# Patch embedding, causal attention and a top-2 mixture of eight experts

A Trainium2 kernel in raw Bass, and a series of changes to it. Each change is traced through the code, then its result is given.

The kernel embeds 64 images as 22 tiles of 108 tokens, runs normalised causal attention, and sends each token to two of eight experts. Each engine runs its own instruction list, and hand-placed semaphores order them. The normalised rows lie in `RB`, a view of `REG`; SP stores the 12 early tiles to `xfull` and `xrows` and the other ten to `xrows`. GpSimd then gathers 128 rows per expert step into four `XR` slots, which lie over the first columns of `REG`: 13 steps in the first pass and 30 in the second. The tensor engine transposes and multiplies these rows, the vector engine splits and gates the results, and GpSimd scatters them to `yrows`.

## The inputs

The reference program's inputs, by name, type and shape:

~~~text
x: float32 [64, 3, 96, 96]
L0_tok_W: float32 [768, 192]
L0_attn_W_attn: float32 [576, 192]
L0_attn_b_attn: float32 [576]
L0_attn_W_o: float32 [192, 192]
L0_attn_b_o: float32 [192]
L0_ffn_router_w: float32 [8, 192]
L0_ffn_w1: float32 [8, 192, 768]
L0_ffn_b1: float32 [8, 768]
L0_ffn_w2: float32 [8, 768, 192]
L0_ffn_b2: float32 [8, 192]
~~~

## The kernel

This version passes the check below. Parts that the changes do not touch are left out, as marked.

~~~python
from contextlib import ExitStack
import numpy as np
import concourse.bass as bass
from concourse import mybir
F32 = mybir.dt.float32
F16 = mybir.dt.float16
BF16 = mybir.dt.bfloat16
U32 = mybir.dt.uint32
ALU = mybir.AluOpType
ACT = mybir.ActivationFunctionType
AX = mybir.AxisListType
B, CIN, IMG, PATCH = 64, 3, 96, 16
SIDE = IMG // PATCH
T = SIDE * SIDE
C, HEADS = 192, 12
HD = C // HEADS
E, F = 8, 768
DTOK = CIN * PATCH * PATCH
KT = DTOK // 128
TI = 3
TT = TI * T
NT = -(-B // TI)
HC = C // 2
HCP = 112
CA, CB = 128, C - 128
CX = CB + 2
HH = HEADS // 2
GH = 3
NG = HEADS // GH
KEYS = GH * T
GC = GH * HD
VD = HD + 1
VG = NG * VD
WQKV = 2 * C + GH * VG
FC = F // 128
LAST = B * T - (NT - 1) * TT
TOPK = 2
ST_ = 128
NS = TOPK * B * T // ST_ + E - 1
GAP, SECOND, ROW = C, C + 1, C + 2
SPARE = NS * ST_
EARLY = 12
FULL = -(-(EARLY * TT * TOPK - E * (ST_ - 1)) // ST_)
TILES = [(0, EARLY), (EARLY, NT)]
COUNTED = [EARLY, NT]
STEPS = [FULL, NS - FULL]
OUTSIDE = 8192.0
CODED = 2048 // TT
CODES = 2 * TOPK
S_X, S_W = 2.0 ** 8, 2.0 ** 10
S_XW = S_X * S_W
S_Q, S_V, S_P, S_G = 2.0 ** 6, 2.0 ** 8, 2.0 ** 12, 2.0 ** 6
EPS = 1e-5
PRODUCTS = [(0, 0), (0, 1), (1, 0)]
LAST_COLUMN = 2 * 127
LOW_A = C + CB
BLOCKS = (0, LOW_A, CA)
HIGH_A, LOWER_A, BOTH_B, HIGH_B_ONES = range(4)
UP_PRODUCTS = [(0, 0, HIGH_A), (0, 0, LOWER_A), (1, 0, HIGH_A), (0, 1, BOTH_B), (1, 1, HIGH_B_ONES)]
ROUTER_PRODUCTS = UP_PRODUCTS[:4] + [(1, 1, BOTH_B)]
LOADED = 8
FETCHED = 7
def need(engine, signal, count):
    if count > 0:
        engine.wait_ge(signal, count)
def build(nc, xt, wtok, wqkv, wo, wr, b1, w1, w2, idf, idh, selq, causal, kmask, eid,
          before, tileno, iota, codes, spare, real, hrows, xfull, xrows, yrows, out):
    ds = bass.ds
    ctx = ExitStack()
    with ctx:
        def sb(name, shape, dt=F32):
            return ctx.enter_context(nc.sbuf_tensor(name, shape, dt))
        def sem(name):
            return ctx.enter_context(nc.semaphore(name))
        HS = sb("H", [128, NT * C])
        H = HS[0:TT, :]
        XRING, VRING, XSLOTS, WSLOTS = 4, 4, 8, 3
        XN = sb("XN", [128, XRING * 4 * TT], F16)
# ... lines 79 to 82 left out
        ST = sb("ST", [TT, 2 * NT * 6])
        MEAN, VAR, DM, LNV, HV, RS = [sb(n, [TT, 2 * NT]) for n in ("MEAN", "VAR", "DM", "LNV", "HV", "RS")]
        SCALE = sb("SCALE", [128, 1])
        EPSV = sb("EPSV", [TT, 1])
        ONE = sb("ONE", [2, 128], F16)
        IDF = sb("IDF", [128, 128])
        IDH = sb("IDH", [128, 128], F16)
        SELQ = sb("SELQ", [T, 128], BF16)
        CAUS = sb("CAUS", [T, T], BF16)
        KM = sb("KM", [HC, 2])
        EID = sb("EID", [TT, E])
        WA = [sb(f"WA{p}", [HC + 1, 2 * WQKV], F16) for p in "hl"]
        WO = [sb(f"WO{p}", [HC + 1, 2 * C], F16) for p in "hl"]
        WR = [sb(f"WR{p}", [128, 2 * E], F16) for p in "hl"]
        WSTG = sb("WSTG", [128, WSLOTS * F])
        XW = KT * TT
        REG = sb("REG", [128, NT * ROW + TOPK * NT * E + NT * E // 2 + 8 * NT + 2 * EARLY * E + FULL * (E - 1)])
        XHL = REG[:, 4 * XW:6 * XW].bitcast(F16)
        XS = [REG[:, n * XW:(n + 1) * XW] for n in range(4)]
        XS += [W1[1][:, 2 * (E * F - n * XW):2 * (E * F - (n - 1) * XW)].bitcast(F32) for n in range(XSLOTS - 4, 0, -1)]
        RB = REG[0:TT, 0:NT * ROW]
        RBH = RB.bitcast(F16)
        KROW = 2 * 2 * TT
        KBR = sb("KBR", [128, 1500])
        KB = KBR[0:HC, 0:2 * KROW]
        WT = [W2[0][:, E * W2E - (2 - p) * KT * C:E * W2E - (1 - p) * KT * C] for p in range(2)]
        cut = [0]
        def after(cols):
            cut[0] += cols
            return KBR[:, cut[0] - cols:cut[0]]
        I32 = mybir.dt.int32
        YO = [after(C) for _ in range(2)]
        EXPF, EXPI, LATE, FOUND, ANY, ISFIRST, UNUSED, TWICE, SOURCE, TARGET = [[None, None] for _ in range(10)]
# ... lines 116 to 121 left out
        LATE, UNUSED = after(TOPK * STEPS[1]), after(STEPS[1])
        cut[0] = 2 * KROW
        dispatch(0)
        BEFORE = after(64).bitcast(F16)[0:TT]
        ONES = after(64).bitcast(F16)[0:TT]
        IOTA = after(64).bitcast(F16)[0:TT]
        TILENO, CODE, SPAREROW, REAL = after(NS), after(TOPK * NT)[0:TT], after(NS), after(1)[0:TT]
        GATE = after(NS)
        SUMS = after(4 * 2 * E)
        CUM = [[SUMS[:, (2 * p + n) * 2 * E:(2 * p + n + 1) * 2 * E] for n in range(2)] for p in range(2)]
        LIMIT = [after(2 * E) for _ in range(2)]
        PASS = [after(2 * E), None]
        TAKEN, SHIFT = after(E), after(E)
        CNTI = [after(E).bitcast(I32) for _ in range(2)]
        DW = TI * (TT + T)
        PTR = sb("PTR", [128, 2 * NG * DW])
        PT = [PTR[0:KEYS, p * NG * DW:(p + 1) * NG * DW].bitcast(F16) for p in range(2)]
        SMALL = [(wtok, WT, 128, KT * C), (wqkv, WA, HC + 1, 2 * WQKV), (wo, WO, HC + 1, 2 * C), (wr, WR, 128, 2 * E),
# ... lines 140 to 146 left out
        G = WSTG[:, 0:2 * F]
        GP = [PTR[:, p * NG * DW:p * NG * DW + F].bitcast(F16) for p in range(2)]
        XRS = 4
        XR = [REG[:, n * ROW:(n + 1) * ROW] for n in range(XRS)]
# ... lines 151 to 155 left out
        XF = [sb(f"XF{n}", [TT, 2 * C]) for n in (1, 2)]
        XP = sb("XP", [TT, 2 * 2 * C], F16)
        QMX = sb("QM", [128, 2 * 2 * DW])
        QM = QMX[0:HC, :]
        YM = QMX[:, 0:4 * ST_].bitcast(F16)
        VP = sb("VP", [TT, VRING * GH * 2 * VG], F16)
        VB = sb("VB", [KEYS, VRING * TI * GH * 2 * VG], F16)
        LG = sb("LG", [TT, NT * E])
        MX = sb("MX", [TT, 2 * HEADS])
        PR = sb("PR", [TT, 2 * HEADS * T])
        RD = sb("RD", [TT, 2 * HEADS])
        YF = sb("YF", [TT, 2 * C])
        YP = sb("YP", [TT, 2 * 2 * C], F16)
        YT = sb("YT", [128, 2 * 4 * ST_], F16)
        XT = sb("XT", [128, 2 * 3 * TT], F16)
        reached = [NT * ROW]
        def beside(cols):
            reached[0] += cols
            return REG[:, reached[0] - cols:reached[0]]
        OH = beside(TOPK * NT * E)[0:TT]
        CHOSEN = beside(NT * E // 2).bitcast(F16)[0:TT]
        RT = beside(8 * NT)[0:TT]
        room = beside(2 * EARLY * E + FULL * (E - 1))
        SAME, REST = room[0:TT, 0:EARLY * E], room[0:TT, EARLY * E:2 * EARLY * E]
        PASSED = [room[:, 2 * EARLY * E:], room[:, 0:STEPS[1] * (E - 1)]]
        OWN = [XF[0][:, 0:TOPK * EARLY * E], WSTG[0:TT, 2 * F:2 * F + TOPK * NT * E]]
        SLOTS, BEYOND = [[XF[0][:, (TOPK + n) * EARLY * E:(TOPK + n + 1) * EARLY * E],
                          WSTG[0:TT, 2 * F + (TOPK + n) * NT * E:2 * F + (TOPK + n + 1) * NT * E]] for n in range(2)]
        SLOTF, HIGH, LOW, SLOTI, BITS = [[room[0:TT, n * TOPK * EARLY:(n + 1) * TOPK * EARLY], PR[:, n * TOPK * NT:(n + 1) * TOPK * NT]]
                                         for n in range(5)]
        SLOTI, BITS = [[ap.bitcast(U32) for ap in aps] for aps in (SLOTI, BITS)]
        LOW[1] = LOW[1][:, 0:TOPK * (NT - EARLY)]
        AT_HIGH = [XP[:, 0:TOPK * EARLY * (STEPS[0] + 1)], VB[0:TT, 0:TOPK * NT * (STEPS[1] + 1)]]
        later = (NT - EARLY) * ST_ // 2
        AT_LOW = [[XN[0:TT, 0:EARLY * ST_], VP[:, 0:EARLY * ST_]],
                  [PTR[0:TT, k * NG * DW + NG * DW // 2:k * NG * DW + NG * DW // 2 + later].bitcast(F16) for k in range(TOPK)]]
        PSA = ctx.enter_context(nc.psum_tensor("PSA", [128, 8 * 512], F32))
        def bank(n, rows, cols, dt=F32):
            v = PSA[0:rows, n * 512:(n + 1) * 512]
            return (v.bitcast(dt) if dt != F32 else v)[:, 0:cols]
        const_in, consts_set = sem("const_in"), sem("consts_set")
        raw_in = [sem(f"raw_in{n}") for n in range(len(SMALL))]
        small_hi, small_lo = sem("small_hi"), sem("small_lo")
        x_in = [sem(f"x_in{n}") for n in range(XSLOTS)]
        xh_done, xl_done, emb_mm, h_done = [sem(n) for n in ("xh_done", "xl_done", "emb_mm", "h_done")]
        st_done, st2_done, mv_done, ln_done, rs_done = [sem(n) for n in ("st_done", "st2_done", "mv_done", "ln_done", "rs_done")]
        n1_row, n1_hi, n1_lo, n1_mm, n1_done = [sem(f"norm1_{n}") for n in ("row", "hi", "lo", "mm", "done")]
        n2_row, n2_hi, n2_lo, n2_mm, n2_done = [sem(f"norm2_{n}") for n in ("row", "hi", "lo", "mm", "done")]
        qk_mm, v_mm = sem("qk_mm"), sem("v_mm")
        qh_done, kh_done, vh_done, vl_done = sem("qh_done"), sem("kh_done"), sem("vh_done"), sem("vl_done")
        v_in = [sem(f"v_in{n}") for n in range(2)]
        s_mm, mx_done, sub_done, p_done = sem("s_mm"), sem("mx_done"), sem("sub_done"), sem("p_done")
        pt_mm, pth_done, ptl_done = sem("pt_mm"), sem("pth_done"), sem("ptl_done")
        o_mm, rd_done, yf_done, yh_done, yl_done = [sem(n) for n in ("o_mm", "rd_done", "yf_done", "yh_done", "yl_done")]
        yt_mm, yt_done, op_mm, h2_done = [sem(n) for n in ("yt_mm", "yt_done", "op_mm", "h2_done")]
        r_mm, lg_done, mi_done = sem("r_mm"), sem("lg_done"), sem("mi_done")
        route, gap_exp = [[sem(f"{n}{p}") for p in range(2)] for n in ("route", "gap_exp")]
        h_stored, h_in = sem("h_stored"), sem("h_in")
        w_in = [sem(f"w_in{n}") for n in range(WSLOTS)]
        w_hi, w_lo = sem("w_hi"), sem("w_lo")
        bias_in = sem("bias_in")
        later_in, ones_set, rows_kept = sem("later_in"), sem("ones_set"), sem("rows_kept")
        rows_stored, rank_mm, count, named, table_mm, table, high_placed, low_placed, coded = [
            [sem(f"{n}{p}") for p in range(2)]
            for n in ("rows_stored", "rank_mm", "count", "named", "table_mm", "table", "high_placed", "low_placed", "coded")]
        rows_in = [sem(f"rows_in{n}") for n in range(XRS)]
        gate_done, xr_mm, xt_done = sem("gate_done"), sem("xr_mm"), sem("xt_done")
        up_mm, gelu_done, gh_done, gl_done, down_mm, y_done = [sem(n) for n in ("up_mm", "gelu_done", "gh_done", "gl_done", "down_mm", "y_done")]
        y_stored = [sem(f"y_stored{u}") for u in range(2)]
        parts_in, summed, out_stored = [sem(f"parts_in{n}") for n in range(len(BATCHES))], sem("summed"), sem("out_stored")
        CONSTS = [(IDF, idf), (IDH, idh), (SELQ, selq), (CAUS, causal), (KM, kmask), (EID, eid)]
        LATER = [(REAL, real), (BEFORE, before), (TILENO, tileno), (IOTA, iota), (CODE, codes), (SPAREROW, spare)]
        CHOICE = [13, 14]
        GATES = [n + 4 for n in CHOICE]
        FILLS = 12
        V_IN = 16 * TI * GH
        RELOADS = 6
        READY = [(3, 6), (5, 10)]
        LOADS = [n for p in range(2) for n in range(p * FULL, FULL + p * STEPS[1], LOADED)]
        block = ctx.enter_context(nc.Block())
        def xhl(u, p):
            return XHL[:, (2 * u + p) * XW:(2 * u + p + 1) * XW]
        def htile(t):
            return H[:, ds(t * C, C)]
        def xn(t, p, c):
            at = (t % XRING * 4 + 2 * p + c) * TT
            return XN[0:HC + 1, at:at + TT]
        def diag(buf, u, n):
            return buf[:, u * n * DW:(u + 1) * n * DW].rearrange("p (b q) -> p b q", q=TT + T)[:, :, 0:T]
        def keys(t, odd):
            at = t % 2 * KROW + odd * 2 * TT
            return KB[:, at:at + 2 * TT]
        def key_pairs(t, c, b, r):
            at = t % 2 * KROW
            pairs = KB[r * 32:(r + 1) * 32, at:at + 4 * TT].rearrange("p (o c k) -> p o c k", o=2, c=2)
            return pairs[:, :, c, b * T:(b + 1) * T]
        def score_banks():
            return PSA[0:TT, 2 * 512:5 * 512].rearrange("p (r k) -> p r k", r=3)[:, :, 0:4 * T].rearrange("p r (h k) -> p r h k", h=4)
        def values(t):
            at = t % VRING * GH * 2 * VG
            return VP[:, at:at + GH * 2 * VG].rearrange("p (h s r) -> p h s r", h=GH, s=2)
        def value_blocks(t):
            at = t % VRING * TI * GH * 2 * VG
            return VB[:, at:at + TI * GH * 2 * VG].rearrange("p (b h s g d) -> p b h s g d", b=TI, h=GH, s=2, g=NG)
        def heads(ap):
            return ap.rearrange("p (r h k) -> p r h k", r=3, h=4)
        def two(buf, t, cols):
            return buf[:, t % 2 * cols:(t % 2 + 1) * cols]
        def rows2(t, at, cols):
            return RBH[:, t * 2 * ROW + at:t * 2 * ROW + at + cols]
        PIECES = 2 * E
        PROJ, ROUT = 208, 448
# ... lines 268 to 273 left out
        def pieces(i):
            return range(max(0, 3 * (i + 2) // 2), min(2 * PIECES, 3 * (i + 3) // 2))
        FIRST_NORM, GROUP, DRAIN = 8, 4, 3
        EMBEDDED = {11: -6, 13: -5, 15: -4, 17: -3, 19: -2, 21: -1}
        def has(t):
            return 0 <= t < NT
        def norm2_at(i):
            at = {t: t + 5 for t in range(NT)}
            at.update({t: NT - 1 + (t - (NT - 6)) // 2 for t in range(NT - 6, NT)})
            return [t for t in range(NT) if at[t] == i]
        def norm2_upto(i):
            return sum(len(norm2_at(j - 1)) for j in range(i + 1))
        def group_end(t):
            return has(t) and (t % GROUP == GROUP - 1 or t == NT - 1)
        def group(t):
            return 2 + t // GROUP
        NORMS = [(0, FIRST_NORM), (FIRST_NORM, NT)]
        NORMS += [(NT + t, NT + min(t + GROUP, NT)) for t in range(0, NT, GROUP)]
        def up_biases(p):
            return W1[1][CB + p:CB + p + 1, :].rearrange("p (e c f) -> p e c f", e=E, c=2)[:, :, 1, :]
        def down_biases(p, row):
            return W2[p][row:row + 1, :].rearrange("p (e c) -> p e c", e=E)[:, :, FC * C:]
        def at_low(p, k):
            return AT_LOW[p][k].rearrange("p (n c) -> p n c", c=ST_)
        def at_high(p):
            return AT_HIGH[p].rearrange("p (n c) -> p n c", c=STEPS[p] + 1)[:, :, 0:STEPS[p]]
        def part(s):
            return (0, s) if s < FULL else (1, s - FULL)
        def entry(table, s):
            p, n = part(s)
            return table[p][:, n:n + 1]
        def counts_at(p):
            return bank(7 if p else 1, ST_, E)
        def ranks_at(p):
            return bank(6, TT, NT * E) if p else bank(1, TT, 64 + EARLY * E)[:, 64:]
        def sums_at(p):
            return bank(7, ST_, CODES * STEPS[1]) if p else bank(1, ST_, 256 + TOPK * STEPS[0])[:, 256:]
        def upto(t):
            return max(0, min(t, NT))
        @block.sync
        def _(sp):
            def patches(t):
                sp.dma_start(XS[t % XSLOTS], xt[t]).then_inc(x_in[t % XSLOTS], 16)
            def values_in(t):
                need(sp, vl_done, t + 2)
                need(sp, o_mm, t - 2)
                ring = t % VRING
                for b in range(TI):
                    for h in range(GH):
                        src = VP[b * T:(b + 1) * T, :].rearrange("p (t h r) -> p t h r", t=VRING, h=GH)[:, ring:ring + 2, h, :]
                        dst = VB[h * T:(h + 1) * T, :].rearrange("p (t b h r) -> p t b h r", t=VRING, b=TI, h=GH)[:, ring:ring + 2, b, h, :]
                        sp.dma_start(dst, src).then_inc(v_in[t // 2 % 2], 16)
            def weights(n):
                need(sp, w_lo, n - WSLOTS + 1)
                slot = n % WSLOTS * F
                at = n % PIECES
                if n < PIECES:
                    sp.dma_start(WSTG[:, slot:slot + F], w1[:, at * F:(at + 1) * F]).then_inc(w_in[n % WSLOTS], 16)
                else:
                    half = W2E // 2
                    sp.dma_start(WSTG[:, slot:slot + half], w2[:, at * half:(at + 1) * half]).then_inc(w_in[n % WSLOTS], 16)
            sp.dma_start(LANDED[0], wtok).then_inc(raw_in[0], 16)
            for t in range(XSLOTS):
                patches(t)
            for n in range(1, len(SMALL)):
                sp.dma_start(LANDED[n], SMALL[n][0]).then_inc(raw_in[n], 16)
            for dst, src in CONSTS:
                sp.dma_start(dst[:, :], src).then_inc(const_in, 16)
            for t in range(XSLOTS, NT):
                sp.wait_ge(xl_done, t - XSLOTS + 1)
                patches(t)
            for n in range(WSLOTS):
                weights(n)
            sp.wait_ge(consts_set, FILLS)
            for i in range(-2, NT + 1):
                if i == 0:
                    for dst, src in LATER:
                        sp.dma_start(dst, src).then_inc(later_in, 16)
                for n in pieces(i - 1):
                    if n + WSLOTS < 2 * PIECES:
                        weights(n + WSLOTS)
                if has(i + 2) and i % 2 == 0:
                    values_in(i + 2)
            def rows(p):
                a, b = TILES[p]
                sp.wait_ge(n2_lo, 2 * b)
                sp.wait_ge(route[p], GATES[p])
                for stored, to in ((rows_stored[0], xfull), (rows_kept, xrows), (rows_stored[1], xrows))[2 * p:2 + p]:
                    for lo, hi in ((0, 96), (96, TT)):
                        sp.dma_start(to.rearrange("(t p) c -> p t c", p=TT)[lo:hi, a:b, :],
                                     RB[lo:hi, a * ROW:b * ROW].rearrange("p (t c) -> p t c", c=ROW)).then_inc(stored, 16)
            def residual_out(p):
                a, b = TILES[p]
                sp.wait_ge(n2_row, b)
                sp.dma_start(hrows.rearrange("(t p) c -> p t c", p=TT)[:, a:b, :],
                             H[:, a * C:b * C].rearrange("p (t c) -> p t c", c=C)).then_inc(h_stored, 16)
            rows(0)
            sp.wait_ge(w_lo, 2 * PIECES)
            for p in range(2):
                sp.dma_start(up_biases(p), B1[p][:, :]).then_inc(bias_in, 16)
            sp.dma_start(down_biases(0, 1), down_biases(1, 0)).then_inc(bias_in, 16)
            residual_out(0)
            residual_out(1)
            rows(1)
            sp.wait_ge(h_stored, 16 * 2)
            for n in range(RELOADS):
                sp.wait_ge(y_done, FULL + 3 + 3 * n)
                a, b = [m * (B * T // 128 // RELOADS) * C for m in (n, n + 1)]
                sp.dma_start(HS[:, a:b], hrows[0:B * T, :].rearrange("(p j) c -> p (j c)", p=128)[:, a:b]).then_inc(h_in, 16)
            for u in range(2):
                sp.wait_ge(y_stored[u], 16 * ((NS + 1 - u) // 2))
            parts = yrows[0:TOPK * B * T, :].rearrange("(p j k) c -> p (j k c)", p=128, k=TOPK)
            for n, (at, tokens, home) in enumerate(BATCHES):
                sp.dma_start(home, parts[:, 2 * at * C:2 * (at + tokens) * C]).then_inc(parts_in[n], 16)
            for n, (at, tokens, home) in enumerate(BATCHES):
                sp.wait_ge(summed, 2 * n + 2)
                sp.dma_start(out.rearrange("(p j) c -> p (j c)", p=128)[:, at * C:(at + tokens) * C],
                             HS[:, at * C:(at + tokens) * C]).then_inc(out_stored, 16)
            sp.wait_ge(out_stored, 16 * len(BATCHES))
        @block.gpsimd
        def _(gp):
# ... lines 395 to 399 left out
            for n, (dst, value) in enumerate(fills):
                need(gp, consts_set, n)
                nc.gpsimd.memset(dst, value).then_inc(consts_set, 1)
            def norm1_row(t):
                need(gp, rs_done, 1 if t < FIRST_NORM else 2)
                need(gp, n1_lo, t - 1)
                nc.gpsimd.tensor_scalar(two(XF[0], t, C), htile(t), MEAN[:, t:t + 1], RS[:, t:t + 1],
                                        ALU.subtract, ALU.mult).then_inc(n1_row, 1)
            def norm1_low(t):
                need(gp, n1_hi, t + 1)
                xp = two(XP, t, 2 * C)
                nc.gpsimd.tensor_tensor(xp[:, C:2 * C], two(XF[0], t, C), xp[:, 0:C], ALU.subtract).then_inc(n1_lo, 1)
            def norm2_row(t):
                need(gp, rs_done, group(t) + 1)
                need(gp, n2_lo, 2 * t - 2)
                nc.gpsimd.tensor_scalar(two(XF[1], t, C), htile(t), MEAN[:, NT + t:NT + t + 1], RS[:, NT + t:NT + t + 1],
                                        ALU.subtract, ALU.mult).then_inc(n2_row, 1)
            def norm2_low(t):
                need(gp, n2_hi, t + 1)
                x = two(XF[1], t, C)
                nc.gpsimd.tensor_tensor(rows2(t, C, CB), x[:, CA:C], rows2(t, CA, CB), ALU.subtract).then_inc(n2_lo, 1)
                nc.gpsimd.tensor_tensor(rows2(t, LOW_A, CA), x[:, 0:CA], rows2(t, 0, CA), ALU.subtract).then_inc(n2_lo, 1)
            def y_low(t):
                need(gp, yh_done, t + 1)
                yp = two(YP, t, 2 * C)
                nc.gpsimd.tensor_tensor(yp[:, C:2 * C], two(YF, t, C), yp[:, 0:C], ALU.subtract).then_inc(yl_done, 1)
            for i in range(-6, NT):
                if has(i + 5):
                    norm1_low(i + 5)
                for t in norm2_at(i - 1):
                    norm2_low(t)
                if has(i - 1):
                    y_low(i - 1)
                if has(i + 6):
                    norm1_row(i + 6)
                for t in norm2_at(i):
                    norm2_row(t)
            def gather_rows(s):
                p, n = part(s)
                if n == 0:
                    gp.wait_ge(rows_kept, 16 * 2)
                    gp.wait_ge(rows_stored[p], 16 * 2)
                    gp.wait_ge(table[p], READY[p][0])
                need(gp, xr_mm, s - XRS + 1)
                need(gp, gate_done, s - XRS + 1)
                gp.indirect_dma_start(out=XR[s % XRS], out_offset=None, in_=(xfull, xrows)[p],
                                      in_offset=bass.IndirectOffsetOnAxis(ap=entry(SOURCE, s), axis=0)).then_inc(rows_in[s % XRS], 16)
            def store_rows(s):
                p, n = part(s)
                if n == 0:
                    gp.wait_ge(table[p], READY[p][1])
                gp.wait_ge(y_done, s + 1)
                gp.indirect_dma_start(out=yrows, out_offset=bass.IndirectOffsetOnAxis(ap=entry(TARGET, s), axis=0),
                                      in_=YO[s % 2], in_offset=None).then_inc(y_stored[s % 2], 16)
            gp.wait_ge(s_mm, NT)
            gp.wait_ge(n2_row, 18)
            nc.gpsimd.memset(YM[CB:CX, :].rearrange("p (u c) -> p u c", u=2)[:, :, 3 * ST_:], S_X).then_inc(ones_set, 1)
            gp.wait_ge(ones_set, 1)
            norm2_low(16)
            norm2_low(17)
            y_low(21)
            norm2_row(18)
            norm2_row(19)
            gather_rows(0)
            gather_rows(1)
            norm2_low(18)
            norm2_low(19)
            gather_rows(2)
            gather_rows(3)
            norm2_row(20)
# ... lines 470 to 489 left out
        def _(act):
            def small_hi_part(n):
                act.wait_ge(raw_in[n], 16)
                nc.scalar.activation(SMALL[n][1][0][:, :], RAW[n], ACT.Copy, scale=S_W).then_inc(small_hi, 1)
            def patch_hi(t):
                act.wait_ge(x_in[t % XSLOTS], 16 * (t // XSLOTS + 1))
                need(act, emb_mm, t - 1)
                nc.scalar.activation(xhl(t % 2, 0), XS[t % XSLOTS], ACT.Copy, scale=S_X).then_inc(xh_done, 1)
            def h_out(t):
                act.wait_ge(emb_mm, t + 1)
                nc.scalar.activation(htile(t), bank(5 + t % 2, TT, C), ACT.Copy, scale=1 / S_XW).then_inc(h_done, 1)
# ... lines 501 to 506 left out
            def norm1_hi(t):
                need(act, n1_row, t + 1)
                need(act, n1_mm, t - 1)
                nc.scalar.activation(two(XP, t, 2 * C)[:, 0:C], two(XF[0], t, C), ACT.Copy).then_inc(n1_hi, 1)
# ... lines 511 to 517 left out
            def norm2_hi(t):
                need(act, n2_row, t + 1)
                nc.scalar.activation(rows2(t, 0, C), two(XF[1], t, C), ACT.Copy).then_inc(n2_hi, 1)
            def norm2_out(t):
                need(act, n2_mm, t + 1)
                need(act, r_mm, t - 1)
                nc.scalar.activation(two(XT, t, 3 * TT), bank(7, 128, 3 * TT, F16), ACT.Copy).then_inc(n2_done, 1)
            def piece_hi(n):
                to, at, raw = piece(n)
                act.wait_ge(w_in[n % WSLOTS], 16 * (n // WSLOTS + 1))
                nc.scalar.activation(to[0][:, at:at + raw.shape[1]], raw, ACT.Copy, scale=S_W).then_inc(w_hi, 1)
            def qk_hi(t):
                need(act, qk_mm, t + 1)
# ... lines 531 to 541 left out
            def exps(t):
                need(act, sub_done, t + 1)
                pr = two(PR, t, HEADS * T)
                nc.scalar.activation(pr, pr, ACT.Exp, scale=HD ** -0.5 / S_Q ** 2).then_inc(p_done, 1)
# ... lines 546 to 550 left out
            def y_hi(t):
                need(act, yf_done, t + 1)
                need(act, yt_mm, t - 1)
                nc.scalar.activation(two(YP, t, 2 * C)[:, 0:C], two(YF, t, C), ACT.Copy).then_inc(yh_done, 1)
# ... lines 555 to 601 left out
            def gaps(p):
                a, b = TILES[p]
                act.wait_ge(route[p], 11)
                nc.scalar.activation(RT[:, NT + a:NT + b], RT[:, a:b], ACT.Exp, scale=1 / S_XW).then_inc(gap_exp[p], 1)
# ... lines 606 to 642 left out
        def _(dve):
            def low(dst, src, scale, hi):
                return nc.vector.scalar_tensor_tensor(dst, src, scale, hi, ALU.mult, ALU.subtract)
            def small_lo_part(n):
                dve.wait_ge(small_hi, n + 1)
                low(SMALL[n][1][1][:, :], RAW[n], S_W, SMALL[n][1][0][:, :]).then_inc(small_lo, 1)
            def patch_lo(t):
                dve.wait_ge(xh_done, t + 1)
                low(xhl(t % 2, 1), XS[t % XSLOTS], S_X, xhl(t % 2, 0)).then_inc(xl_done, 1)
            def stats(t):
                dve.wait_ge(h_done, t + 1)
                nc.vector.bn_stats(ST[:, t * 6:t * 6 + 6], htile(t)).then_inc(st_done, 1)
            def stats2(t):
                dve.wait_ge(h2_done, t + 1)
                nc.vector.bn_stats(ST[:, (NT + t) * 6:(NT + t) * 6 + 6], htile(t)).then_inc(st2_done, 1)
            def variances(n):
# ... lines 659 to 666 left out
                dve.wait_ge(mv_done, 9 * n + 3)
                nc.vector.tensor_scalar(mean, mean, 0.5, None, ALU.mult).then_inc(mv_done, 1)
                nc.vector.scalar_tensor_tensor(dm, dm, 0.25 * C, dm, ALU.mult, ALU.mult).then_inc(mv_done, 1)
                dve.wait_ge(mv_done, 9 * n + 5)
# ... lines 671 to 673 left out
            def refine(n):
                a, b = NORMS[n]
                rs, t1 = RS[:, a:b], DM[:, a:b]
                dve.wait_ge(ln_done, 2 * n + 2)
                nc.vector.tensor_tensor(t1, rs, HV[:, a:b], ALU.mult).then_inc(mv_done, 1)
                dve.wait_ge(mv_done, 9 * n + 8)
                nc.vector.tensor_tensor(t1, t1, rs, ALU.mult).then_inc(mv_done, 1)
                dve.wait_ge(mv_done, 9 * n + 9)
                nc.vector.scalar_tensor_tensor(rs, t1, 1.5, rs, ALU.add, ALU.mult).then_inc(rs_done, 1)
            def v_lo(t):
                need(dve, vh_done, t + 1)
                low(values(t)[:, :, 1, :], bank(1, TT, GH * VG).rearrange("p (h r) -> p h r", h=GH), S_V / S_XW,
                    values(t)[:, :, 0, :]).then_inc(vl_done, 1)
# ... lines 687 to 694 left out
            def probs_lo(t):
                need(dve, pth_done, t + 1)
                low(diag(PT[1], t % 2, NG), bank(5, KEYS, NG * TT).rearrange("p (b q) -> p b q", q=T), S_P, diag(PT[0], t % 2, NG)).then_inc(ptl_done, 1)
# ... lines 698 to 706 left out
            def residual(t):
                need(dve, op_mm, t + 1)
                need(dve, o_mm, upto(t + 2))
                nc.vector.scalar_tensor_tensor(htile(t), bank(6, TT, 512)[:, PROJ:PROJ + C], 1 / S_XW, htile(t), ALU.mult, ALU.add).then_inc(h2_done, 1)
            def logits(t):
                need(dve, r_mm, t + 1)
                nc.vector.tensor_copy(LG[:, t * E:(t + 1) * E], bank(6, TT, 512)[:, ROUT:ROUT + E]).then_inc(lg_done, 1)
            def piece_lo(n):
                to, at, raw = piece(n)
                dve.wait_ge(w_hi, n + 1)
                rows, cols = CB if n < PIECES and n % 2 else 128, raw.shape[1]
                low(to[1][0:rows, at:at + cols], raw[0:rows], S_W, to[0][0:rows, at:at + cols]).then_inc(w_lo, 1)
            def step(i):
                if has(i):
# ... lines 721 to 759 left out
            def by_expert(ap):
                return ap.rearrange("p (t e) -> p t e", e=E)
            def choose(p, k):
# ... lines 763 to 790 left out
                else:
                    nc.vector.tensor_tensor(CHOSEN[:, a * E:b * E], first, taken, ALU.add).then_inc(done, 1)
                    if p:
                        dve.wait_ge(done, 13)
                        last = CHOSEN[:, (NT - 1) * E:NT * E]
                        nc.vector.tensor_scalar(last, last, REAL[:, 0:1], None, ALU.mult).then_inc(done, 1)
            carry = RB.rearrange("p (t c) -> p t c", c=ROW)
            def gates(p):
                a, b = TILES[p]
# ... lines 800 to 808 left out
            def tile_counts(p):
# ... lines 810 to 813 left out
                else:
                    nc.vector.tensor_scalar(CNTI[p], counts_at(p), 0.0, None, ALU.add).then_inc(done, 1)
                dve.wait_ge(done, 1)
                nc.vector.tensor_scalar(CNTI[p], CNTI[p], 7, None, ALU.logical_shift_right).then_inc(done, 1)
                dve.wait_ge(done, 2)
                nc.vector.tensor_copy(CUM[p][0][:, E:2 * E], CNTI[p]).then_inc(done, 1)
# ... lines 820 to 824 left out
                if p:
                    nc.vector.tensor_scalar(LIMIT[p], CUM[p][1], float(ST_), None, ALU.mult).then_inc(done, 1)
                    dve.wait_ge(done, 7)
                    nc.vector.tensor_tensor(SHIFT, LIMIT[p][:, E - 1:2 * E - 1], TAKEN, ALU.subtract).then_inc(done, 1)
# ... lines 829 to 832 left out
            def name_experts(p):
# ... lines 834 to 836 left out
                if p == 0:
                    nc.vector.tensor_scalar(PASS[p], CUM[p][1], float(FULL), None, ALU.min).then_inc(done, 1)
                    dve.wait_ge(done, 1)
                    ends = PASS[p]
# ... lines 841 to 848 left out
            def place(p):
# ... lines 850 to 871 left out
                dve.wait_ge(done, 14)
                nc.vector.tensor_scalar(BITS[p], SLOTI[p], 7, None, ALU.logical_shift_right).then_inc(done, 1)
                dve.wait_ge(done, 15)
                nc.vector.tensor_copy(HIGH[p], BITS[p]).then_inc(done, 1)
# ... lines 876 to 896 left out
            def sources_full():
# ... lines 898 to 904 left out
                nc.vector.tensor_scalar(SOURCE[0], ANY[0], -1.0, 0.0, ALU.add, ALU.max).then_inc(done, 1)
                nc.vector.tensor_scalar(ISFIRST[0], FOUND[0][:, 0:n], 0.0, None, ALU.is_gt).then_inc(done, 1)
                dve.wait_ge(done, 4)
                nc.vector.scalar_tensor_tensor(TWICE[0], ANY[0], 2.0, ISFIRST[0], ALU.mult, ALU.subtract).then_inc(done, 1)
                dve.wait_ge(done, 5)
                nc.vector.tensor_scalar(TARGET[0], TWICE[0], -1.0, None, ALU.add).then_inc(done, 1)
            def sources_rest():
                done = table[1]
# ... lines 913 to 923 left out
                nc.vector.tensor_scalar(SOURCE[1], ANY[1], -1.0, 0.0, ALU.add, ALU.max).then_inc(done, 1)
                nc.vector.tensor_scalar(ISFIRST[1], FOUND[1][:, 0:n], 0.0, None, ALU.is_gt).then_inc(done, 1)
                nc.vector.scalar_tensor_tensor(UNUSED, ANY[1], 0.0, SPAREROW[:, FULL:NS], ALU.is_equal, ALU.mult).then_inc(done, 1)
                dve.wait_ge(done, 6)
# ... lines 928 to 930 left out
                dve.wait_ge(done, 9)
                nc.vector.tensor_scalar(TARGET[1], TWICE[1], -1.0, None, ALU.add).then_inc(done, 1)
            def rows_out(s):
                u = s % 2
                dve.wait_ge(xr_mm, s + 1)
                need(dve, up_mm, s - 1)
                at = u * 4 * ST_
                nc.vector.tensor_copy(YM[:, at:at + 3 * ST_], bank(5, 128, 3 * ST_, F16)).then_inc(xt_done, 1)
                nc.vector.tensor_copy(YM[0:CB, at + HIGH_B_ONES * ST_:at + 4 * ST_], bank(5, CB, 3 * ST_, F16)[:, BOTH_B * ST_:]).then_inc(xt_done, 1)
                dve.wait_ge(rows_in[s % XRS], 16 * (s // XRS + 1))
                x = XR[s % XRS]
                nc.vector.scalar_tensor_tensor(GATE[:, s:s + 1], entry(ISFIRST, s), x[:, GAP:GAP + 1], x[:, SECOND:SECOND + 1],
                                               ALU.mult, ALU.add).then_inc(gate_done, 1)
            def hidden_lo(s):
                dve.wait_ge(gh_done, s + 1)
                g = slice(s % 2 * F, (s % 2 + 1) * F)
                low(GP[1][:, g], G[:, g], S_G, GP[0][:, g]).then_inc(gl_done, 1)
            def gated(s):
                dve.wait_ge(down_mm, s + 1)
                dve.wait_ge(gate_done, s + 1)
                need(dve, y_stored[s % 2], 16 * (s // 2))
                nc.vector.tensor_scalar(YO[s % 2], bank(4, ST_, C), GATE[:, s:s + 1], None, ALU.mult).then_inc(y_done, 1)
            stats(NT - 1)
            variances(1)
            for i in range(NT):
# ... lines 956 to 958 left out
                elif i == 18:
                    dve.wait_ge(later_in, 16 * len(LATER))
                    choose(0, 1)
                elif i == 19:
# ... lines 963 to 979 left out
            stats2(20)
            name_experts(0)
            logits(16)
            logits(17)
            rows_out(0)
            rows_out(1)
            residual(21)
            stats2(21)
            variances(group(21))
            rows_out(2)
            hidden_lo(0)
            refine(group(21))
            logits(18)
            logits(19)
            rows_out(3)
            hidden_lo(1)
            gated(0)
            hidden_lo(2)
            rows_out(4)
            gated(1)
            hidden_lo(3)
            rows_out(5)
            logits(20)
            logits(21)
            for s in range(2, NS):
                if s == 2:
                    choose(1, 0)
# ... lines 1007 to 1011 left out
                if s == 10:
                    sources_rest()
                    rows_out(FULL)
                    rows_out(FULL + 1)
                elif s != FULL - 4 and s + 4 < NS:
                    rows_out(s + 4)
                if s == 4:
                    dve.wait_ge(pt_mm, NT)
# ... lines 1020 to 1042 left out
        def _(pe):
# ... lines 1044 to 1191 left out
            def ranks(p):
                pe.wait_ge(route[p], CHOICE[p])
                pe.wait_ge(later_in, 16 * len(LATER))
                if p:
                    pe.wait_ge(n2_done, NT)
# ... lines 1197 to 1224 left out
            def transpose_rows(s):
                pe.wait_ge(rows_in[s % XRS], 16 * (s // XRS + 1))
                need(pe, xt_done, 2 * s)
                x = XR[s % XRS].bitcast(F16)
                for n, at in enumerate(BLOCKS):
                    ins = nc.tensor.transpose(bank(5, 128, 3 * ST_, F16)[:, n * ST_:(n + 1) * ST_], x[:, at:at + 128], IDH[:, :])
                ins.then_inc(xr_mm, 1)
            def w1_at(e, f):
                rows = {(0, 0): 128, (1, 0): 128, (0, 1): 128, (1, 1): CX}
                return {(p, c): W1[p][0:n, ds(e * (2 * F) + (c * F + f * 128), 128)] for (p, c), n in rows.items()}
            def w2_at(e, f):
                if f == FC:
                    return [W2[0][0:2, ds(e * W2E + FC * C, C)]]
                return [W2[p][:, ds(e * W2E + f * C, C)] for p in range(2)]
            def address(ap, skip):
                start = nc.lookup_mloc(ap.tensor).addr + skip
                nc.lower_val(ap.offset * 2 + start, [mybir.EngineType.PE])
            def up_addresses(e, f):
                for ap in w1_at(e, f).values():
                    address(ap, LAST_COLUMN)
            def down_addresses(e, f):
                for ap in w2_at(e, f):
                    address(ap, 0)
            def up(s, u, e, below):
                pe.wait_ge(xt_done, 2 * s + 2)
                need(pe, gelu_done, s - 1)
                for f in range(FC):
                    w = f % (FC // 2) * ST_
                    weights = w1_at(e, f)
                    for k, (a, c, n) in enumerate(UP_PRODUCTS):
                        at = (u * 4 + n) * ST_
                        rows = CX if n == HIGH_B_ONES else 128
                        ins = nc.tensor.matmul(bank(2 * u + f // (FC // 2), 128, FC // 2 * ST_)[:, w:w + ST_],
                                               weights[a, c], YM[0:rows, at:at + ST_], start=k == 0, stop=k == len(UP_PRODUCTS) - 1)
                    if below is not None:
                        down_addresses(below, f)
                if below is not None:
                    down_addresses(below, FC)
                ins.then_inc(up_mm, 1)
            def down(s, u, e, ahead):
                pe.wait_ge(gl_done, s + 1)
                need(pe, y_done, s)
                for f in range(FC):
                    weights = w2_at(e, f)
                    for a, b in PRODUCTS:
                        at = (u * FC + f) * ST_
                        nc.tensor.matmul(bank(4, ST_, C), GP[a][:, at:at + ST_], weights[b],
                                         start=(f, a, b) == (0, 0, 0), stop=False)
                    if ahead is not None:
                        up_addresses(ahead, f)
                ins = nc.tensor.matmul(bank(4, ST_, C), ONE[:, :], w2_at(e, FC)[0], start=False, stop=True)
                ins.then_inc(down_mm, 1)
            def experts(p, s, n):
                return nc.values_load_multi_w_load_instructions(EXPI[p][0:1, ds(s, n)], [mybir.EngineType.PE],
                                                                min_val=0, max_val=E - 1,
                                                                skip_runtime_bounds_check_because="the table counts E - 1 comparisons")[1]
            expert = {}
            def load_experts(s):
                p, at = part(s)
                n = min(LOADED, STEPS[p] - at)
                expert.update(zip(range(s, s + n), experts(p, at, n)))
# ... lines 1286 to 1299 left out
            pe.wait_ge(bias_in, 16 * 3)
            pe.wait_ge(ones_set, 1)
            pe.wait_ge(kh_done, 2 * NT)
            pe.wait_ge(sub_done, NT)
# ... lines 1304 to 1343 left out
def kernel(**inputs):
# ... lines 1345 to 1347 left out
    def arr(name):
        return np.asarray(inputs[name])
# ... lines 1350 to 1355 left out
    def blocks(w):
        return np.stack([w[0:CA], np.concatenate([w[CA:], w[CA:]])], 1)
# ... lines 1358 to 1373 left out
    data = {
# ... lines 1375 to 1388 left out
        "tileno": np.tile(np.arange(NS), (ST_, 1)).astype(np.float32),
        "iota": np.tile(np.arange(128), (TT, 1)).astype(np.float16),
        "codes": np.tile(TT * (np.arange(NT) % CODED), TOPK)[None, :].repeat(TT, 0).astype(np.float32) + tok[:, None].astype(np.float32) + 1,
        "spare": (np.arange(NS)[None, :] * ST_ + np.arange(ST_)[:, None] + TOPK * NT * TT + 1).astype(np.float32),
        "real": (tok[:, None] < LAST).astype(np.float32),
        "eid": np.tile(E - np.arange(E), (TT, 1)).astype(np.float32),
# ... lines 1395 to 1399 left out
    for name, a in data.items():
        arrays[name] = np.ascontiguousarray(a)
        args.append(nc.dram_tensor(name, a.shape, mybir.dt.from_np(a.dtype), kind="ExternalInput").ap())
    args.append(nc.dram_tensor("hrows", (NT * TT, C), F32, kind="Internal").ap())
    args.append(nc.dram_tensor("xfull", (EARLY * TT, ROW), F32, kind="Internal").ap())
    args.append(nc.dram_tensor("xrows", (NT * TT, ROW), F32, kind="Internal").ap())
    args.append(nc.dram_tensor("yrows", (TOPK * NT * TT + SPARE, C), F32, kind="Internal").ap())
    args.append(nc.dram_tensor("out", (B * T, C), F32, kind="ExternalOutput").ap())
# ... lines 1408 to 1411 left out
~~~

## The check

Each version is built for the chip and then run in the instruction-level simulator with its race detector on. The run must end, and the outputs must be finite and agree with the reference within bounds. A version can fail by a data race (a PSUM bank conflict among them), a semaphore race, a deadlock, NaN or inf, wrong values, a read of memory that it has not written, or a refusal by the build. The simulator fills memory that was never written with NaN and refuses most reads of bytes that still belong to an earlier tile.

## Change 1, to the kernel above

~~~diff
--- before.py
+++ after.py
@@ -437,7 +437,6 @@
             def gather_rows(s):
                 p, n = part(s)
                 if n == 0:
-                    gp.wait_ge(rows_kept, 16 * 2)
                     gp.wait_ge(rows_stored[p], 16 * 2)
                     gp.wait_ge(table[p], READY[p][0])
                 need(gp, xr_mm, s - XRS + 1)
~~~

The change removes from gather_rows the wait on rows_kept, the semaphore raised when rows(0) has copied its part of RB into xrows. Two things are to be checked: whether the copy from RB to xrows has finished reading before the first gathers write XR over the same columns of REG, and whether the early rows of xrows have landed before second-pass gathers read them.

`rows(0)` issues four DMAs on the SP queue. Two copy `RB` columns 0 to 2327 into `xfull` and add 16 each to `rows_stored[0]`; two copy the same columns into `xrows` and add 16 each to `rows_kept`. `XR` is `REG[:, n * ROW:(n + 1) * ROW]` for four slots, so it covers columns 0 to 775, the rows of tiles 0 to 3. `gather_rows(0)` now waits for `rows_stored[0]` at 32 and for `table[0]`, then writes `XR[0]` from the Pool queue. Neither count speaks for the `xrows` pair, which SP issues after the `xfull` pair. The Trainium skill's DMA page lets only a completed semaphore order two DMAs. The gather can overwrite columns 0 to 193 while the copy into `xrows` still reads them: a data race on `REG`.

For the second pass, `gather_rows(13)` waits for `rows_stored[1]` at 32. Those increments come from `rows(1)`, which writes rows 1296 to 2375 of `xrows`. Rows 0 to 1295 raise only `rows_kept`, which no printed wait asks for any more. A second fault there would lie 13 gathers later, so the write to `XR[0]` is met first.

Verdict: it fails with a data race.

Result: the version failed with a data race.

~~~text
RaceCondition: Single-core race (core 0)
WRITE(REG) without proper synchronization with prior op READ(REG) that updates rows_kept to 16, but this WRITE only waited on rows_kept >= 0. Both are SDMA packets (numbered per (queue, engine) ring, over the whole run, in the order their producers registered them): prior is packets on HWDGE queue of SP (qSPDynamicHW) engines 0,1,2,3,4,5,6,7,8,9,10,11,12,13,14,15 (#172 on engine 0); current is packets on SWDGE queue 0 (qPoolDynamic) engines 0,1,2,3,4,5,6,7,8,9,10,11,12,13,14,15 (#0 on engine 0): different DMA queues, and nothing but a waited semaphore orders packets across queues. Remedy: wait [cut]
[cut]
~~~

## Change 2, to the kernel above

~~~diff
--- before.py
+++ after.py
@@ -214,7 +214,7 @@
         w_in = [sem(f"w_in{n}") for n in range(WSLOTS)]
         w_hi, w_lo = sem("w_hi"), sem("w_lo")
         bias_in = sem("bias_in")
-        later_in, ones_set, rows_kept = sem("later_in"), sem("ones_set"), sem("rows_kept")
+        later_in, ones_set = sem("later_in"), sem("ones_set")
         rows_stored, rank_mm, count, named, table_mm, table, high_placed, low_placed, coded = [
             [sem(f"{n}{p}") for p in range(2)]
             for n in ("rows_stored", "rank_mm", "count", "named", "table_mm", "table", "high_placed", "low_placed", "coded")]
@@ -358,10 +358,10 @@
                 a, b = TILES[p]
                 sp.wait_ge(n2_lo, 2 * b)
                 sp.wait_ge(route[p], GATES[p])
-                for stored, to in ((rows_stored[0], xfull), (rows_kept, xrows), (rows_stored[1], xrows))[2 * p:2 + p]:
+                for m, to in ((0, xfull), (1, xrows))[p:]:
                     for lo, hi in ((0, 96), (96, TT)):
                         sp.dma_start(to.rearrange("(t p) c -> p t c", p=TT)[lo:hi, a:b, :],
-                                     RB[lo:hi, a * ROW:b * ROW].rearrange("p (t c) -> p t c", c=ROW)).then_inc(stored, 16)
+                                     RB[lo:hi, a * ROW:b * ROW].rearrange("p (t c) -> p t c", c=ROW)).then_inc(rows_stored[m], 16)
             def residual_out(p):
                 a, b = TILES[p]
                 sp.wait_ge(n2_row, b)
@@ -437,8 +437,7 @@
             def gather_rows(s):
                 p, n = part(s)
                 if n == 0:
-                    gp.wait_ge(rows_kept, 16 * 2)
-                    gp.wait_ge(rows_stored[p], 16 * 2)
+                    gp.wait_ge(rows_stored[p], 16 * 2 * (1 + p))
                     gp.wait_ge(table[p], READY[p][0])
                 need(gp, xr_mm, s - XRS + 1)
                 need(gp, gate_done, s - XRS + 1)
@@ -989,9 +988,9 @@
             rows_out(2)
             hidden_lo(0)
             refine(group(21))
+            rows_out(3)
             logits(18)
             logits(19)
-            rows_out(3)
             hidden_lo(1)
             gated(0)
             hidden_lo(2)
~~~

The change drops rows_kept, counts both parts of xrows on rows_stored[1], adapts the waits in gather_rows, and moves rows_out(3) ahead of logits(18) and logits(19). Two things are to be checked: whether the first gathers into XR start only after rows(0) has finished reading RB for xrows, and whether rows_out(3) can complete without the tensor engine needing the two later logits first.

In `rows(0)` the slice `[p:]` takes both pairs. Two DMAs into `xfull` add 32 in all to `rows_stored[0]`, and two into `xrows` add 32 to `rows_stored[1]`. All four read `RB` columns 0 to 2327. `gather_rows(0)` waits for `rows_stored[p]` at `16 * 2 * (1 + p)`, which for `p = 0` is `rows_stored[0]` at 32. It then writes `XR[0]`, columns 0 to 193 of `REG`. Nothing in that wait counts the `xrows` pair; only `gather_rows(13)` asks for `rows_stored[1]`, at 64. The Trainium skill's DMA page gives no order between the SP and Pool queues without a semaphore, so the gather's write races with the store's read of `REG`.

`rows_out(3)` waits for `xr_mm` at 4, the count `transpose_rows(3)` raises. `logits(18)` and `logits(19)` now stand behind it, and they empty the `ROUT` columns of bank 6, which carry no tile index. If the tensor engine, in lines left out, queues router work that needs those columns emptied ahead of `transpose_rows(3)`, the move closes a circle as a second fault. The race is met first, because `gather_rows(0)` precedes every row transpose.

Verdict: it fails with a data race.

Result: the version failed with a data race.

~~~text
RaceCondition: Single-core race (core 0)
WRITE(REG) without proper synchronization with prior op READ(REG) that updates rows_stored1 to 16, but this WRITE only waited on rows_stored1 >= 0. Both are SDMA packets (numbered per (queue, engine) ring, over the whole run, in the order their producers registered them): prior is packets on HWDGE queue of SP (qSPDynamicHW) engines 0,1,2,3,4,5,6,7,8,9,10,11,12,13,14,15 (#172 on engine 0); current is packets on SWDGE queue 0 (qPoolDynamic) engines 0,1,2,3,4,5,6,7,8,9,10,11,12,13,14,15 (#0 on engine 0): different DMA queues, and nothing but a waited semaphore orders packets across queues. Remedy [cut]
[cut]
~~~

## Change 3, to the kernel above

~~~diff
--- before.py
+++ after.py
@@ -358,10 +358,9 @@
                 a, b = TILES[p]
                 sp.wait_ge(n2_lo, 2 * b)
                 sp.wait_ge(route[p], GATES[p])
-                for stored, to in ((rows_stored[0], xfull), (rows_kept, xrows), (rows_stored[1], xrows))[2 * p:2 + p]:
-                    for lo, hi in ((0, 96), (96, TT)):
-                        sp.dma_start(to.rearrange("(t p) c -> p t c", p=TT)[lo:hi, a:b, :],
-                                     RB[lo:hi, a * ROW:b * ROW].rearrange("p (t c) -> p t c", c=ROW)).then_inc(stored, 16)
+                for lo, hi in ((0, 96), (96, TT)):
+                    sp.dma_start(xrows.rearrange("(t p) c -> p t c", p=TT)[lo:hi, a:b, :],
+                                 RB[lo:hi, a * ROW:b * ROW].rearrange("p (t c) -> p t c", c=ROW)).then_inc(rows_stored[p], 16)
             def residual_out(p):
                 a, b = TILES[p]
                 sp.wait_ge(n2_row, b)
@@ -437,12 +436,11 @@
             def gather_rows(s):
                 p, n = part(s)
                 if n == 0:
-                    gp.wait_ge(rows_kept, 16 * 2)
                     gp.wait_ge(rows_stored[p], 16 * 2)
                     gp.wait_ge(table[p], READY[p][0])
                 need(gp, xr_mm, s - XRS + 1)
                 need(gp, gate_done, s - XRS + 1)
-                gp.indirect_dma_start(out=XR[s % XRS], out_offset=None, in_=(xfull, xrows)[p],
+                gp.indirect_dma_start(out=XR[s % XRS], out_offset=None, in_=xrows,
                                       in_offset=bass.IndirectOffsetOnAxis(ap=entry(SOURCE, s), axis=0)).then_inc(rows_in[s % XRS], 16)
             def store_rows(s):
                 p, n = part(s)
~~~

The change stores each part of RB once, into xrows under rows_stored[p], and makes both passes gather from xrows without rows_kept. Two things are to be checked: whether first-pass gathers from xrows are free of conflict with the rows(1) store into that tensor, and whether rows_stored[0] alone covers every read of RB that must end before gathers write XR.

`rows(0)` writes tiles 0 to 11, which the `(t p) c` layout places in rows 0 to 1295 of `xrows`; `rows(1)` writes tiles 12 to 21, rows 1296 to 2375. In the kernel above, the same `SOURCE[0]` entries index `xfull`, which has `EARLY * TT` = 1296 rows in the same layout, and that kernel passes. Every first-pass index is thus below 1296, and the gathers share no byte with `rows(1)`. Two DMAs raise `rows_stored[0]` to 32, the count `gather_rows(0)` waits for, so those rows have landed. `gather_rows(13)` adds `rows_stored[1]` at 32, on a queue that has already passed the first wait, so both parts have landed for the second pass.

The four `XR` slots cover columns 0 to 775 of `REG`. `rows(0)` now reads columns 0 to 2327 through just two DMAs, partitions 0 to 95 and 96 to 107, and both count on `rows_stored[0]`; 32 therefore means both reads have ended. The dropped `rows_kept` stood behind the same `n2_lo` and `route[0]` waits, so it carried no further order. `rows(1)` reads columns 2328 to 4267, clear of `XR`.

Verdict: it passes the check.

Result: the version passed the check.

## Change 4, to the kernel above

~~~diff
--- before.py
+++ after.py
@@ -442,7 +442,7 @@
                     gp.wait_ge(table[p], READY[p][0])
                 need(gp, xr_mm, s - XRS + 1)
                 need(gp, gate_done, s - XRS + 1)
-                gp.indirect_dma_start(out=XR[s % XRS], out_offset=None, in_=(xfull, xrows)[p],
+                gp.indirect_dma_start(out=XR[s % XRS], out_offset=None, in_=xrows,
                                       in_offset=bass.IndirectOffsetOnAxis(ap=entry(SOURCE, s), axis=0)).then_inc(rows_in[s % XRS], 16)
             def store_rows(s):
                 p, n = part(s)
~~~

The change makes gathers of both passes read xrows, while rows(0) still stores the early rows into both xfull and xrows. Two things are to be checked: whether the wait on rows_kept guarantees that every row SOURCE[0] names has landed in xrows, and whether first-pass gathers from xrows are free of conflict with the rows(1) store into the same tensor.

`rows(0)` still issues two DMAs from `RB` into `xrows`, for partitions 0 to 95 and 96 to 107 of tiles 0 to 11, and each adds 16 to `rows_kept`. They fill rows 0 to 1295 in the layout `(t p) c`. `gather_rows(0)` waits for `rows_kept` at 32, the full count of both. In the kernel above the same `SOURCE[0]` entries index `xfull`, which has `EARLY * TT` = 1296 rows in that layout, and that kernel passes. No entry exceeds 1295, so every row named has landed, with the values `xfull` holds. The wait on `rows_stored[0]` also stays, so the copies into `xfull` have finished reading `RB` before `XR` is written.

`rows(1)` takes `TILES[1]`, tiles 12 to 21, and writes rows 1296 to 2375 of `xrows`. The first-pass gathers read only rows below 1296, so the store may overlap them in time without sharing a byte. For the second pass the expression `(xfull, xrows)[p]` already chose `xrows`, and `gather_rows(13)` keeps its wait for `rows_stored[1]` at 32. Every gathered row is written before it is read.

Verdict: it passes the check.

Result: the version passed the check.
